# Output projection reworked to full-depth matmuls through an SBUF-to-SBUF regroup, run one batch group later, with routing scratch folded into the attention output buffer

A Trainium2 kernel in raw Bass, reviewed for correctness before it was run.

## The reference

~~~python
import numpy as np
import jax
import jax.numpy as jnp
def _softmax(x, axis=-1):
    return jax.nn.softmax(x, axis=axis)
def _gelu(x):
    return jax.nn.gelu(x, approximate=True)
def _silu(x):
    return jax.nn.silu(x)
def _sigmoid(x):
    return jax.nn.sigmoid(x)
def _layernorm(x, axis=-1, eps=1e-05):
    m = jnp.mean(x, axis=axis, keepdims=True)
    v = jnp.var(x, axis=axis, keepdims=True)
    return (x - m) / jnp.sqrt(v + eps)
def _scatter_add(tgt, idx, src, axis=0):
    return tgt.at[idx].add(src)
def _segment_sum(src, seg, n):
    return jax.ops.segment_sum(src, seg, n)
kernel_name = 'mk_recurrent_d1_jaxref_r8_28b398'
def setup_inputs(seed: int=0):
    np.random.seed(seed)
    _w = jnp.asarray
    def _L0_attn_setup():
        import jax, jax.numpy as jnp
        import numpy as np
        H = 16
        G = 4
        DIM = 128
        HD = DIM // H // G
        key = jax.random.key(seed)
        k1, k2, k3 = jax.random.split(key, 3)
        x = jax.random.normal(k1, (8, 512, DIM), dtype=jnp.float32)
        w_qkvw = jax.random.normal(k2, (DIM, 4 * DIM), dtype=jnp.float32) * 0.02
        w_out = jax.random.normal(k3, (DIM, DIM), dtype=jnp.float32) * 0.02
        return {'x': x, 'w_qkvw': w_qkvw, 'w_out': w_out}
    _L0_attn_in = _L0_attn_setup()
    def _L0_ffn_setup():
        import jax, jax.numpy as jnp
        import numpy as np
        B, S, D, F, E = (1, 128, 128, 512, 8)
        EPS = 1e-05
        def _sublayer(xs, g, b, W1e, b1e, W2e, b2e):
            mu = jnp.mean(xs, axis=-1, keepdims=True)
            var = jnp.mean(jnp.square(xs - mu), axis=-1, keepdims=True)
            h = (xs - mu) * jax.lax.rsqrt(var + EPS) * g + b
            return xs + jax.nn.relu(h @ W1e.T + b1e) @ W2e.T + b2e
        key = jax.random.key(seed)
        ks = jax.random.split(key, 4)
        x = jax.random.normal(ks[0], (B, S, D), jnp.float32)
        centroids = jax.random.normal(ks[1], (E, D), jnp.float32) * 0.1
        gamma = jnp.ones((E, D), jnp.float32)
        beta = jnp.zeros((E, D), jnp.float32)
        W1 = jax.random.normal(ks[2], (E, F, D), jnp.float32) * 0.02
        b1 = jnp.zeros((E, F), jnp.float32)
        W2 = jax.random.normal(ks[3], (E, D, F), jnp.float32) * 0.02
        b2 = jnp.zeros((E, D), jnp.float32)
        return {'x': x, 'centroids': centroids, 'gamma': gamma, 'beta': beta, 'W1': W1, 'b1': b1, 'W2': W2, 'b2': b2}
    _L0_ffn_in = _L0_ffn_setup()
    _d = {'L0_attn_x': _L0_attn_in['x'], 'L0_attn_w_qkvw': _L0_attn_in['w_qkvw'], 'L0_attn_w_out': _L0_attn_in['w_out'], 'L0_ffn_centroids': _L0_ffn_in['centroids'], 'L0_ffn_gamma': _L0_ffn_in['gamma'], 'L0_ffn_beta': _L0_ffn_in['beta'], 'L0_ffn_W1': _L0_ffn_in['W1'], 'L0_ffn_b1': _L0_ffn_in['b1'], 'L0_ffn_W2': _L0_ffn_in['W2'], 'L0_ffn_b2': _L0_ffn_in['b2']}
    _x0 = _d['L0_attn_x']
    _d['L0_attn_x'] = jax.random.normal(jax.random.fold_in(jax.random.key(seed), 1), (32, 256, 128), dtype=_x0.dtype)
    del _x0
    return _d
def reference(L0_attn_x, L0_attn_w_qkvw, L0_attn_w_out, L0_ffn_centroids, L0_ffn_gamma, L0_ffn_beta, L0_ffn_W1, L0_ffn_b1, L0_ffn_W2, L0_ffn_b2):
    def _L0_attn_ref(x, w_qkvw, w_out):
        import jax, jax.numpy as jnp
        import numpy as np
        H = 16
        G = 4
        DIM = 128
        HD = DIM // H // G
        B, S, dim = x.shape
        qkvw = x @ w_qkvw
        chunks = jnp.split(qkvw, G, axis=-1)
        subs = [jnp.split(t, G, axis=-1) for t in chunks]
        q = jnp.concatenate([subs[i][0] for i in range(4)], axis=0)
        k = jnp.concatenate([subs[i][1] for i in range(4)], axis=0)
        v = jnp.concatenate([subs[i][2] for i in range(4)], axis=0)
        w = jnp.concatenate([subs[i][3] for i in range(4)], axis=0)
        def shp(t):
            return t.reshape(B * G, H, -1, HD).swapaxes(1, 2)
        q, k, v = (shp(q), shp(k), shp(v))
        w = w.reshape(B * G, H, -1, HD)
        scale = HD ** (-0.5)
        scores = q @ k.swapaxes(-2, -1) * scale
        attn = jax.nn.softmax(scores, axis=-1)
        o = (attn @ v).swapaxes(1, 2).reshape(B, S, dim)
        return o * w.reshape(B, S, dim) @ w_out
    def _L0_ffn_ref(x, centroids, gamma, beta, W1, b1, W2, b2):
        import jax, jax.numpy as jnp
        import numpy as np
        B, S, D, F, E = (1, 128, 128, 512, 8)
        EPS = 1e-05
        def _sublayer(xs, g, b, W1e, b1e, W2e, b2e):
            mu = jnp.mean(xs, axis=-1, keepdims=True)
            var = jnp.mean(jnp.square(xs - mu), axis=-1, keepdims=True)
            h = (xs - mu) * jax.lax.rsqrt(var + EPS) * g + b
            return xs + jax.nn.relu(h @ W1e.T + b1e) @ W2e.T + b2e
        feats = x.reshape(-1, x.shape[-1])
        scores = jax.lax.stop_gradient(feats @ centroids.T)
        expert = jnp.argmax(scores, axis=1)
        onehot = jax.nn.one_hot(expert, E, dtype=feats.dtype)
        alpha = jax.nn.sigmoid(jnp.sum(feats * centroids[expert], axis=-1, keepdims=True))
        ys = jax.vmap(_sublayer, in_axes=(None, 0, 0, 0, 0, 0, 0))(feats, gamma, beta, W1, b1, W2, b2)
        y = jnp.einsum('te,etd->td', onehot, ys)
        out = alpha * y + (1.0 - alpha) * feats
        return out.reshape(x.shape)
    x = L0_attn_x
    xn = _layernorm(x, axis=-1)
    s = _L0_attn_ref(xn, L0_attn_w_qkvw, L0_attn_w_out)
    g = _silu(_L0_ffn_ref(xn, L0_ffn_centroids, L0_ffn_gamma, L0_ffn_beta, L0_ffn_W1, L0_ffn_b1, L0_ffn_W2, L0_ffn_b2))
    x = x + s * g
    return x
_drawn_inputs = setup_inputs
def setup_inputs(seed=0):
    import zlib
    import numpy as np
    out = dict(_drawn_inputs(seed))
    spreads = {'L0_ffn_gamma': (1.0, 0.6),
     'L0_ffn_beta': (0.0, 0.8),
     'L0_ffn_b1': (0.0, 0.8),
     'L0_ffn_b2': (0.0, 0.8)}
    factors = {'L0_attn_w_qkvw': 8.0,
     'L0_attn_w_out': 8.0,
     'L0_ffn_centroids': 8.0,
     'L0_ffn_W1': 8.0,
     'L0_ffn_W2': 8.0}
    for name, (base, spread) in spreads.items():
        noise = np.random.default_rng([zlib.crc32(name.encode()), seed]).standard_normal(out[name].shape)
        drawn = base * np.exp(spread * noise) if base else spread * noise
        out[name] = jnp.asarray(drawn.astype(out[name].dtype))
    for name, factor in factors.items():
        out[name] = (out[name] * factor).astype(out[name].dtype)
    return out
~~~

## The kernel before

This version passed the check below.

Parts that the change does not touch are left out, as marked.

~~~python
from contextlib import ExitStack
import concourse.bass as bass
from concourse import mybir
F32 = mybir.dt.float32
BF16 = mybir.dt.bfloat16
I32 = mybir.dt.int32
U32 = mybir.dt.uint32
ALU = mybir.AluOpType
ACT = mybir.ActivationFunctionType
AX_X = mybir.AxisListType.X
P = 128
D = 128
B, S = 32, 256
NT = B * S // P
H = 16
NI = 4
NR = 4
C = D // NI
NP = C // 2
SCALE = 2.0 ** -0.5
EPS = 1e-5
E = 8
F = 512
FC = F // P
FT = 72
FTL = FT + 4
W1C = F + FC
GT = 8
NG = NT // GT
NBG = 4
BGT = NT // NBG
HP = NP // 2
N = HP * H
SZ = H * N
NQ = 2 * NI
FFN_BGS = (1, 2)
PER_BG = FT // len(FFN_BGS)
FFN_STEPS = [5, 4] * 4
ZERO_DMAS = -(-FTL * D // SZ)
class Count:
# ... lines 41 to 47 left out
    def step(self, eng, ins):
        self.inc(ins)
        self.wait(eng)
    def turn(self, it, per):
        self.start, self.per, self.base = self.n, per, it * per
    def left(self, turns):
        assert self.n - self.start == self.per, (self.n - self.start, self.per)
        self.n, self.base = self.start + turns * self.per, 0
def work_uses(bg, last):
    uses = []
    for q in range(NQ):
        m = q // 2
        if q % 2 == 0 and (m < NI - 1 or not last):
            uses += [(q, "vw", bg * NI + m + 1, j) for j in range(2)]
        if q == 4 and not last:
            uses += [(q, "xT", bg + 1, j) for j in range(4)]
        if q % 2 == 1 and (m < 2 or not last):
            uses += [(q, "qk", bg * NI + m + 2, j) for j in range(2)]
        if q == NQ - 1:
            uses += [(NQ, "oT", bg, j) for j in range(4)]
    return uses
def program(nc, x, w_qkvw, w_out, centroids, gamma, beta, W1, b1, W2, b2, out):
    with ExitStack() as ctx:
        def sb(name, shape, dt=F32):
            return ctx.enter_context(nc.sbuf_tensor(name, shape, dt))
        def sem(name):
            return ctx.enter_context(nc.semaphore(name))
        xs_dram = nc.dram_tensor("xs_dram", [FTL * P, D], F32, kind="Internal").ap()
        y_dram = nc.dram_tensor("y_dram", [FT * P, D], F32, kind="Internal").ap()
        xf = x.rearrange("b s d -> (b s) d")
        outf = out.rearrange("b s d -> (b s) d")
        A = sb("A", [P, SZ])
        Bb = sb("Bb", [P, SZ])
        EXY = sb("EXY", [P, 2, 3, SZ])
        QK = sb("QK", [P, 2, 2, 2, NP, H])
        VW = sb("VW", [P, 2, 2, 2, NP, H])
        x_bg = sb("x_bg", [P, BGT, D])
        xnT = sb("xnT", [P, BGT * P])
        OO = sb("OO", [P, 2 * H * D])
        O = OO[:, 0:H * D].rearrange("p (h c) -> p h c", h=H)
        OT = OO[:, H * D:]
        xhat = sb("xhat", [P, NT * D])
        s_all = xhat
        WW = sb("WW", [P, E * W1C + E * F])
        W1s = WW[:, 0:E * W1C]
        W2s = WW[:, E * W1C:]
        f_all = WW[:, 0:NT * D]
        w1slot = sb("w1slot", [P, 2, W1C])
        xs = sb("xs", [P, 2, D])
        xsT = sb("xsT", [P, 2, P])
        hT = sb("hT", [P, 2, FC, P])
        ysb = sb("ysb", [P, 2, D])
        wq = sb("wq", [P, NI * NR * C])
        wo = sb("wo", [P, NI, D])
        ident = sb("ident", [P, P])
        perm = sb("perm", [P, P])
        tri = sb("tri", [P, P], BF16)
        onesb = sb("onesb", [P, P], BF16)
        ones = sb("ones", [1, P])
        eps = sb("eps", [P, 1])
        b2row = sb("b2row", [1, E * D])
        small = sb("small", [3 * E + E * FC, D])
        smallT = sb("smallT", [P, 3 * E + E * FC])
        cT, gT, bT = (smallT[:, E * n:E * n + E] for n in range(3))
        b1T = smallT[:, 3 * E:]
        RS = sb("RS", [P, NT])
        NM = sb("NM", [P, NT])
        alpha = sb("alpha", [P, NT])
        slot = sb("slot", [P, NT], U32)
        ids = sb("ids", [P, FTL], I32)
        st = sb("st", [P, GT, 6])
        mv = sb("mv", [P, GT, 2])
        dev = sb("dev", [P, GT])
        rs = sb("rs", [P, GT])
        nm = sb("nm", [P, GT])
        rden = sb("rden", [P, N])
        idle = sb("idle", [P, 1])
        osb = sb("osb", [P, 2, N])
        rt = sb("rt", [P, 8, NT])
        r8 = sb("r8", [P, 8, E])
        tot_i = sb("tot_i", [P, E], I32)
        tile_no = sb("tile_no", [P, FTL])
        ids_f = sb("ids_f", [P, FTL])
        flat = EXY[:, :, :, :].rearrange("p a b n -> p (a b n)")
        w1raw = flat[:, 0:E * F].rearrange("p (m d) -> p m d", d=D)
        w2raw = flat[:, E * F:2 * E * F].rearrange("p (e f) -> p e f", f=F)
        x_st = flat[:, 8192:10240].rearrange("p (s k d) -> p s k d", s=2, k=GT)
        xn_st = flat[:, 10240:12288].rearrange("p (s k d) -> p s k d", s=2, k=GT)
        xnT_g = A[:, 0:GT * P]
        zeros = Bb
        scores = OO[:, 0:512].rearrange("p (t e) -> p t e", e=E)
        eq = OO[:, 512:1024].rearrange("p (t e) -> p t e", e=E)
        oh = OO[:, 1024:1536].rearrange("p (t e) -> p t e", e=E)
        cum = [OO[:, 1536 + 512 * n:2048 + 512 * n].rearrange("p (t e) -> p t e", e=E) for n in range(2)]
        ohb = sb("ohb", [P, NT * E], BF16)
        bank = [ctx.enter_context(nc.psum_tensor(f"bank{n}", [P, 512], F32)) for n in range(8)]
        work = bank[0:2]
        sums = bank[2:4]
        hT_ps, xsT_ps, y_ps, out_ps = bank[4:8]
        small_in, w_in, wraw_in = sem("small_in"), sem("w_in"), sem("wraw_in")
        x_in = [sem("x_in0"), sem("x_in1")]
        zeroed, scattered, gathered = sem("zeroed"), sem("scattered"), sem("gathered")
        consts, dve_own = sem("consts"), sem("dve_own")
        pool_own = sem("pool_own")
        smallT_ps, smallT_ready = sem("smallT_ps"), sem("smallT_ready")
        var1, dev1 = sem("var_ready"), sem("dev_ready")
        xn_ready, xnT_ps, xnT_sb = sem("xn_ready"), sem("xnT_ps"), sem("xnT_sb")
        sc_ps, sc_ready = sem("sc_ps"), sem("sc_ready")
        oh_ready, prefix_ps, mx_ready, emx_ready = sem("oh_ready"), sem("prefix_ps"), sem("mx_ready"), sem("emx_ready")
        route_ready, xhat_ready = sem("route_ready"), sem("xhat_ready")
        wT_ps, wT_ready, b1_ps, w1_ready = sem("wT_ps"), sem("wT_ready"), sem("b1_ps"), sem("w1_ready")
        xbg_in, xnb_ready = sem("xbg_in"), sem("xnb_ready")
        filled = {k: sem(k + "_ps") for k in ("qk", "vw", "xT", "oT")}
        ready = {k: sem(k + "_ready") for k in ("qk", "vw", "xT", "oT")}
        s_ready, exp_ready = sem("s_ready"), sem("exp_ready")
        ev0_ready, ev1_ready = sem("ev0_ready"), sem("ev1_ready")
        sum_ready, f_ready = sem("sum_ready"), sem("f_ready")
        proj_ps, proj_ready = sem("proj_ps"), sem("proj_ready")
        xs_in = [sem("xs_in0"), sem("xs_in1")]
        w1_in = [sem("w1_in0"), sem("w1_in1")]
        y_out = [sem("y_out0"), sem("y_out1")]
        xsT_full, xsT_ready = sem("xsT_full"), sem("xsT_ready")
        h_full, h_ready = sem("h_full"), sem("h_ready")
        y_full, y_ready = sem("y_full"), sem("y_ready")
        fx_in = [sem("fx_in0"), sem("fx_in1")]
        fxn_ready, z_ready, g_ready, res_ready = sem("fxn_ready"), sem("z_ready"), sem("g_ready"), sem("res_ready")
        res_out = [sem("res_out0"), sem("res_out1")]
        block = ctx.enter_context(nc.Block())
        def bgs(eng, body):
            body(0, None)
            with eng.Fori(0, len(FFN_BGS)) as turn:
                body(turn + FFN_BGS[0], turn)
            body(NBG - 1, None)
        def ffn_tiles(turn):
            k, steps = 0, []
            for n in FFN_STEPS:
                steps.append([(turn * PER_BG + k + j, turn * (PER_BG // 2), k + j) for j in range(n)])
                k += n
            return steps
        NF = 4 * D
# ... lines 188 to 190 left out
        fin_r = [Bb[:, (2 + n) * NF:(3 + n) * NF] for n in range(2)]
        def fin_rows(ap, bg, i):
            t0 = i * BGT + bg * 4
            return ap[bass.ds(t0 * P, NF // D * P), :].rearrange("(k p) d -> p k d", p=P)
        @block.sync
        def _(sp):
            def load_x(g, s):
                sp.dma_start(x_st[:, s], xf[bass.ds(g * (GT * P), GT * P), :].rearrange("(k p) d -> p k d", p=P))\
                    .then_inc(x_in[s], 16)
            load_x(0, 0)
            load_x(1, 1)
            sp.dma_start(wq[:, :], w_qkvw).then_inc(w_in, 16)
            for i in range(NI):
                sp.dma_start(wo[C * i:C * i + C, :, :], w_out.rearrange("(j c) n -> c j n", c=C)).then_inc(w_in, 16)
            sp.dma_start(b2row[:, :], b2.rearrange("(a e) d -> a (e d)", a=1)).then_inc(w_in, 16)
            with sp.Fori(0, NG // 2 - 1) as it:
                for s in range(2):
                    sp.wait_ge(xn_ready, it * 2 + s + 1)
                    load_x(it * 2 + s + 2, s)
            def load_bg(bg):
                for k in range(0, BGT, GT):
                    sp.dma_start(x_bg[:, k:k + GT, :], xf[bass.ds(bg * (BGT * P) + k * P, GT * P), :]
                                 .rearrange("(k p) d -> p k d", p=P)).then_inc(xbg_in, 16)
            load_bg(0)
            def load_xs(k, half, j):
                sp.dma_start(xs[:, j % 2, :], xs_dram[bass.ds(k * P, P), :]).then_inc(xs_in[j % 2], 16)
            def load_w1(k, half, j):
                e = sp.value_load(ids[0:1, bass.ds(k, 1)], min_val=0, max_val=E - 1)
                sp.dma_start(w1slot[:, j % 2, :], W1s[:, bass.ds(e * W1C, W1C)]).then_inc(w1_in[j % 2], 16)
            for s in range(2):
                sp.sem_inc(y_out[s], 16)
                sp.sem_inc(res_out[s], 16)
            def body(bg, turn):
                if turn is None and bg == NBG - 1:
                    return
                sp.wait_ge(filled["xT"], bg * 4 + 4)
                load_bg(bg + 1)
                if turn is None:
                    sp.wait_ge(route_ready, 2)
                    sp.wait_ge(w1_ready, 1)
                    sp.wait_ge(scattered, 16 * NT)
                    for k in range(2):
                        load_xs(k, 0, k)
                        load_w1(k, 0, k)
                    for k in range(2, 4):
                        sp.wait_ge(xsT_full, k - 1)
                        load_xs(k, 0, k)
                    sp.wait_ge(h_ready, FC)
                    load_w1(2, 0, 2)
                    return
                for steps in ffn_tiles(turn):
                    for k, half, j in steps:
                        sp.wait_ge(xsT_full, k + 3)
                        load_xs(k + 4, half, j + 4)
                        sp.wait_ge(h_ready, (k + 2) * FC)
                        load_w1(k + 3, half, j + 3)
                        sp.wait_ge(y_ready, k + 2)
                        sp.dma_start(y_dram[bass.ds(k * P, P), :], ysb[:, j % 2, :]).then_inc(y_out[j % 2], 16)
            bgs(sp, body)
            def load_fin(bg, i):
                sp.dma_start(fin_x[i % 2].rearrange("p (k d) -> p k d", d=D), fin_rows(xf, bg, i))\
                    .then_inc(fx_in[i % 2], 16)
            def store_fin(bg, i):
                sp.wait_ge(res_ready, bg * NI + i + 1)
                sp.dma_start(fin_rows(outf, bg, i), fin_r[i % 2].rearrange("p (k d) -> p k d", d=D))\
                    .then_inc(res_out[i % 2], 16)
            sp.wait_ge(f_ready, NBG * NQ)
            load_fin(0, 0)
            load_fin(0, 1)
# ... lines 260 to 267 left out
            for s in range(2):
                sp.wait_ge(res_out[s], 16 * (1 + NBG * NI // 2))
        @block.gpsimd
        def _(pool):
# ... lines 272 to 285 left out
            pool.iota(tile_no[:, :], [[1, FTL]], base=0, channel_multiplier=0,
                      allow_small_or_imprecise_dtypes=True).then_inc(consts, 1)
            own.step(pool, pool.memset(zeros[:, :], 0.0))
            flat_xs = xs_dram.rearrange("(p r) d -> p (r d)", p=P)
# ... lines 290 to 297 left out
            for t in range(NT):
                pool.indirect_dma_start(out=xs_dram, out_offset=bass.IndirectOffsetOnAxis(ap=slot[:, t:t + 1], axis=0),
                                        in_=xhat[:, t * D:(t + 1) * D], in_offset=None).then_inc(scattered, 16)
            def ev1(n, q):
                if q % 2 == 0:
                    pool.wait_ge(ready["vw"], n + 2)
                pool.wait_ge(exp_ready, n + 1)
                if not (isinstance(n, int) and n < 2):
# ... lines 306 to 312 left out
            ev1(0, 0)
            def body(bg, turn):
                last = turn is None and bg == NBG - 1
                for q in range(NQ):
# ... lines 317 to 331 left out
        def _(act):
            for n, w in enumerate((centroids, gamma, beta)):
                act.dma_start(small[E * n:E * n + E, :], w).then_inc(small_in, 16)
            act.dma_start(small[3 * E:, :], b1.rearrange("e (c f) -> (e c) f", c=FC)).then_inc(small_in, 16)
            act.dma_start(w1raw, W1.rearrange("e (c p) d -> p (e c) d", p=P)).then_inc(wraw_in, 16)
            act.dma_start(w2raw, W2.rearrange("e n f -> n e f")).then_inc(wraw_in, 16)
            act.wait_ge(smallT_ps, 1)
            act.activation(smallT[:, :], work[0][:, 0:3 * E + E * FC], ACT.Copy).then_inc(smallT_ready, 1)
            def group(g, s, first):
                act.wait_ge(var1, g * 2 + 1)
                act.activation(dev[:, :], mv[:, :, 1], ACT.Sqrt, bias=eps[:, 0:1]).then_inc(dev1, 1)
                for j in range(2):
                    act.wait_ge(xnT_ps, g * 2 + j + 1)
                    if j == 0 and not first:
                        act.wait_ge(sc_ps, g)
                    act.activation(xnT_g[:, 512 * j:512 * j + 512], work[j][:, :], ACT.Copy).then_inc(xnT_sb, 1)
                act.wait_ge(var1, g * 2 + 2)
                act.activation(dev[:, :], mv[:, :, 1], ACT.Sqrt, bias=eps[:, 0:1]).then_inc(dev1, 1)
                act.wait_ge(sc_ps, g + 1)
                act.activation(scores[:, bass.ds(g * GT, GT), :].rearrange("p t e -> p (t e)"), out_ps[:, 0:GT * E],
                               ACT.Copy).then_inc(sc_ready, 1)
            act.wait_ge(consts, 7)
            group(0, 0, True)
            group(1, 1, False)
            with act.Fori(1, NG // 2) as it:
                for s in range(2):
                    group(it * 2 + s, s, False)
            act.wait_ge(mx_ready, 1)
            act.activation(rt[:, 2, :], rt[:, 0, :], ACT.Exp, scale=-1.0).then_inc(emx_ready, 1)
            for u in range(2 * E):
                act.wait_ge(wT_ps, u + 1)
                e = u % E
                dst = W1s[:, e * W1C:e * W1C + F] if u < E else W2s[:, e * F:(e + 1) * F]
                act.activation(dst, work[u % 2][:, :], ACT.Copy).then_inc(wT_ready, 1)
            def normalise(bg):
                act.wait_ge(xbg_in, (bg + 1) * (16 * BGT // GT))
                for k in range(BGT):
                    t = bg * BGT + k
                    ins = act.activation(x_bg[:, k, :], x_bg[:, k, :], ACT.Identity, scale=RS[:, bass.ds(t, 1)],
                                         bias=NM[:, bass.ds(t, 1)])
                ins.then_inc(xnb_ready, 1)
            def evac(kind, n, j, u):
                per = 2 if kind in ("qk", "vw") else 4
                act.wait_ge(filled[kind], n * per + j + 1)
                src = work[u % 2]
                if kind == "xT":
                    if j == 0 and not isinstance(n, int) or isinstance(n, int) and n:
                        act.wait_ge(filled["vw"], n * 2 * NI)
                    tok = xnT[:, :].rearrange("p (h b a) -> p b h a", h=H, a=H)
                    dst = tok[:, 2 * j:2 * j + 2, :, :]
                    src = src[:, :].rearrange("p (b h a) -> p b h a", b=2, h=H)
                elif kind == "oT":
                    if not isinstance(n, int) or n:
                        act.wait_ge(proj_ps, n * NI)
                    dst = OT.rearrange("p (m h a) -> p h m a", h=H, a=4)[:, 4 * j:4 * j + 4, :, :]
                    src = src[:, :].rearrange("p (h m a) -> p h m a", h=4, a=4)
                else:
                    parity = evac.parity
                    if not isinstance(n, int) or n >= 2:
                        act.wait_ge(s_ready if kind == "qk" else f_ready, n * 2 - 2)
                    buf = QK if kind == "qk" else VW
                    hh = H // 2
                    dst = buf[:, parity, :, :, :, hh * j:hh * j + hh].rearrange("p d r c h -> p d (r c) h")
                    src = src[:, :].rearrange("p (h rc d) -> p d rc h", h=hh, d=2)
                act.activation(dst, src, ACT.Copy).then_inc(ready[kind], 1)
            def exp(n, q):
                act.wait_ge(s_ready, n + 1)
                if not (isinstance(n, int) and n < 2):
                    act.wait_ge(sum_ready, n - 1)
                act.activation(EXY[:, q % 2, 0, :], A[:, :], ACT.Exp, scale=SCALE).then_inc(exp_ready, 1)
            def evac_xsT(k, j):
                act.wait_ge(xsT_full, k + 1)
                if not (isinstance(k, int) and k < 2):
                    act.wait_ge(h_full, k - 1)
                act.activation(xsT[:, j % 2, :], xsT_ps[:, 0:P], ACT.Copy).then_inc(xsT_ready, 1)
            def relu(k, j):
                act.wait_ge(h_full, k + 1)
                if not (isinstance(k, int) and k < 2):
                    act.wait_ge(y_full, k)
                for c in range(FC):
                    act.activation(hT[:, j % 2, c, :], hT_ps[:, c * P:(c + 1) * P], ACT.Relu,
                                   bias=w1slot[:, j % 2, F + c:F + c + 1]).then_inc(h_ready, 1)
            def evac_y(k, half, j):
                act.wait_ge(y_full, k + 2)
                act.wait_ge(y_out[j % 2], (half + j // 2 + 1) * 16)
                act.activation(ysb[:, j % 2, :], y_ps[:, 0:D], ACT.Copy).then_inc(y_ready, 1)
            act.sem_inc(y_ready, 1)
            normalise(0)
            for j in range(4):
                evac("xT", 0, j, j)
            for n, (kind, c) in enumerate((("qk", 0), ("vw", 0), ("qk", 1))):
                for j in range(2):
                    evac.parity = c % 2
                    evac(kind, c, j, 2 * n + j)
            act.wait_ge(wT_ps, 2 * E)
            exp(0, 0)
            exp(1, 1)
            def body(bg, turn):
                last = turn is None and bg == NBG - 1
                uses = work_uses(bg, last)
                ffn = ffn_tiles(turn) if turn is not None else [[]] * NQ
                for q in range(NQ + 1):
                    for u, (qq, kind, n, j) in enumerate(uses):
                        if qq == q:
                            evac.parity = {0: 1, 1: 0, 2: 0, 3: 1, 4: 1, 5: 0, 6: 0, 7: 1}.get(q)
                            evac(kind, n, j, u)
                    if q == NQ:
                        if turn is None and not last:
                            act.wait_ge(scattered, 16 * NT)
                        for i in range(NI):
                            w = bg * NI + i
                            act.wait_ge(proj_ps, w + 1)
                            act.activation(s_all[:, bass.ds(w * 512, 512)], out_ps[:, :], ACT.Copy)\
                                .then_inc(proj_ready, 1)
                        break
                    for k, half, j in ffn[q]:
                        evac_xsT(k + 2, j + 2)
                        relu(k + 1, j + 1)
                        evac_y(k, half, j)
                    if q == 2 and not last:
                        normalise(bg + 1)
                    if not last or q < NQ - 2:
                        exp(bg * NQ + q + 2, q)
                if turn is None and not last:
                    evac_xsT(0, 0)
                    evac_xsT(1, 1)
                    relu(0, 0)
            bgs(act, body)
            with act.Fori(0, NBG) as bg:
                for i in range(NI):
                    act.wait_ge(fx_in[i % 2], (bg * 2 + i // 2 + 1) * 16)
                    for k in range(4):
                        t = bg * 4 + i * BGT + k
                        ins = act.activation(fin_n[i % 2][:, k * D:(k + 1) * D], fin_x[i % 2][:, k * D:(k + 1) * D],
                                             ACT.Identity, scale=RS[:, bass.ds(t, 1)], bias=NM[:, bass.ds(t, 1)])
                    ins.then_inc(fxn_ready, 1)
                    act.wait_ge(z_ready, bg * NI + i + 1)
                    act.activation(fin_z[i % 2], fin_z[i % 2], ACT.Silu).then_inc(g_ready, 1)
        @block.tensor
        def _(pe):
            pe.wait_ge(consts, 7)
            pe.wait_ge(small_in, 64)
            rows = 3 * E + E * FC
            pe.transpose(work[0][:, 0:rows], small[:, :], ident[0:rows, 0:rows]).then_inc(smallT_ps, 1)
            pe.wait_ge(smallT_ready, 1)
            def group(g, s, first):
                pe.wait_ge(xn_ready, g + 1)
                for j in range(2):
# ... lines 480 to 498 left out
            pe.matmul(sums[0][:, :], tri[:, :], ohb[:, :], start=True, stop=True)
            pe.matmul(sums[1][:, :], onesb[:, :], ohb[:, :], start=True, stop=True).then_inc(prefix_ps, 1)
            pe.wait_ge(wraw_in, 32)
            pe.wait_ge(xnT_sb, 2 * NG)
# ... lines 503 to 535 left out
            def copied(kind, n, j):
                per = 2 if kind in ("qk", "vw") else 4
                pe.wait_ge(ready[kind], n * per + j + 1)
            def sum_keys(n, q):
                pe.wait_ge(ev0_ready, n + 1)
                pe.wait_ge(ev1_ready, n + 1)
                if not (isinstance(n, int) and n < 2):
                    pe.wait_ge(f_ready, n - 1)
                for g in range(H):
# ... lines 545 to 547 left out
            def ffn_transpose(k, half, j):
                pe.wait_ge(xs_in[j % 2], (half + j // 2 + 1) * 16)
                if not (isinstance(k, int) and k < 1):
                    pe.wait_ge(xsT_ready, k)
                pe.transpose(xsT_ps[:, 0:P], xs[:, j % 2, :], ident[:, :]).then_inc(xsT_full, 1)
            def ffn_up(k, half, j):
                pe.wait_ge(w1_in[j % 2], (half + j // 2 + 1) * 16)
                pe.wait_ge(xsT_ready, k + 1)
                if not (isinstance(k, int) and k < 1):
                    pe.wait_ge(h_ready, k * FC)
                for c in range(FC):
                    ins = pe.matmul(hT_ps[:, c * P:(c + 1) * P], w1slot[:, j % 2, c * P:(c + 1) * P],
                                    xsT[:, j % 2, :], start=True, stop=True)
                ins.then_inc(h_full, 1)
            def ffn_down(k, half, j):
                e = pe.value_load(ids[0:1, bass.ds(k, 1)], min_val=0, max_val=E - 1)
                pe.wait_ge(y_ready, k + 1)
                pe.matmul(y_ps[:, 0:D], ones[:, :], b2row[:, bass.ds(e * D, D)], start=True, stop=False)
                pe.wait_ge(h_ready, (k + 1) * FC)
                for c in range(FC):
                    ins = pe.matmul(y_ps[:, 0:D], hT[:, j % 2, c, :], W2s[:, bass.ds(e * F + c * P, D)],
                                    start=False, stop=(c == FC - 1))
                ins.then_inc(y_full, 1)
            pe.sem_inc(y_full, 1)
            pe.wait_ge(wT_ready, 2 * E)
            pe.wait_ge(w_in, 16 * (2 + NI))
            for j in range(4):
                if j >= 2:
                    copied("xT", 0, j - 2)
                fill("xT", 0, j, j)
            copied("xT", 0, 3)
            for n, (kind, c) in enumerate((("qk", 0), ("vw", 0), ("qk", 1))):
                for j in range(2):
                    if n:
                        copied(*(("qk", 0), ("vw", 0))[n - 1], j)
                    fill.i = c % NI
                    fill(kind, c, j, 2 * n + j)
            sum_ready_first = 0
            sum_keys(sum_ready_first, 0)
            def body(bg, turn):
                last = turn is None and bg == NBG - 1
                uses = work_uses(bg, last)
                if isinstance(bg, int) and bg == 0:
                    before = [("qk", 1, 0), ("qk", 1, 1)]
                else:
                    before = [("oT", bg - 1, 2), ("oT", bg - 1, 3)]
                before += [(kind, n, j) for _, kind, n, j in uses]
                ffn = ffn_tiles(turn) if turn is not None else [[]] * NQ
                for q in range(NQ + 1):
                    for u, (qq, kind, n, j) in enumerate(uses):
                        if qq == q:
                            if kind in ("qk", "vw"):
                                fill.i = (q // 2 + (1 if kind == "vw" else 2)) % NI
                                if fill.i == 0 and j == 0:
                                    pe.wait_ge(ready["xT"], bg * 4 + 8)
                            copied(*before[u])
                            fill(kind, n, j, u)
                    if q == NQ:
                        for i in range(NI):
                            w = bg * NI + i
                            if i == 0:
                                pe.wait_ge(ready["oT"], bg * 4 + 4)
                            if not (isinstance(w, int) and w < 1):
                                pe.wait_ge(proj_ready, w)
                            ot = OT[C * i:C * i + C, :].rearrange("c (j b m) -> c j b m", j=4, b=4)
                            for b in range(4):
                                for j in range(4):
                                    ins = pe.matmul(out_ps[:, b * D:(b + 1) * D], ot[:, j, b, :],
                                                    wo[C * i:C * i + C, j, :], start=(j == 0), stop=(j == 3))
                            ins.then_inc(proj_ps, 1)
                        break
                    for k, half, j in ffn[q]:
                        ffn_transpose(k + 2, half, j + 2)
                        ffn_up(k + 1, half, j + 1)
                        ffn_down(k, half, j)
                    if not last or q < NQ - 1:
                        sum_keys(bg * NQ + q + 1, q + 1)
                if turn is None and not last:
                    ffn_transpose(0, 0, 0)
                    ffn_transpose(1, 0, 1)
                    ffn_up(0, 0, 0)
            bgs(pe, body)
        @block.vector
        def _(dve):
            own = Count(dve_own)
            def group(g, s, it, first):
                dve.wait_ge(x_in[s], (it + 1) * 16)
                for half in range(2):
# ... lines 636 to 677 left out
            for e in range(E):
                own.inc(dve.tensor_tensor(oh[:, :, e], eq[:, :, e], taken, ALU.is_gt))
                own.step(dve, dve.tensor_tensor(taken, taken, eq[:, :, e], ALU.max))
            dve.tensor_copy(ohb[:, :], oh.rearrange("p t e -> p (t e)")).then_inc(oh_ready, 1)
            dve.wait_ge(prefix_ps, 1)
            in_tile = sums[0][:, :].rearrange("p (t e) -> p t e", e=E)
# ... lines 684 to 708 left out
            own.step(dve, dve.tensor_reduce(rt[:, 3, :], eq, AX_X, ALU.add))
            dve.tensor_copy(slot[:, :], rt[:, 3, :]).then_inc(route_ready, 1)
            own.step(dve, dve.tensor_scalar(ids_f[:, :], tile_no[:, :], ends[:, 0:1], None, ALU.is_ge))
            for e in range(1, E - 1):
                own.step(dve, dve.scalar_tensor_tensor(out=ids_f[:, :], in0=tile_no[:, :], scalar=ends[:, e:e + 1],
                                                       in1=ids_f[:, :], op0=ALU.is_ge, op1=ALU.add))
            dve.tensor_copy(ids[:, :], ids_f[:, :]).then_inc(route_ready, 1)
            dve.wait_ge(emx_ready, 1)
            own.step(dve, dve.tensor_scalar(rt[:, 4, :], emx, 1.0, None, ALU.add))
# ... lines 718 to 722 left out
            for e in range(E):
                ins = dve.tensor_scalar(w1v[:, e, 0:F], w1v[:, e, 0:F], gT[:, e:e + 1], None, ALU.mult)
            ins.then_inc(w1_ready, 1)
            def view(t):
                return t.rearrange("p (g r h) -> p g r h", g=H, h=H)
# ... lines 728 to 731 left out
            def scores_of(n, q):
                m, p0 = (q // 2) % 2, HP * (q % 2)
                if q % 2 == 0:
                    dve.wait_ge(ready["qk"], n + 2)
                if not (isinstance(n, int) and n == 0):
                    dve.wait_ge(exp_ready, n)
# ... lines 738 to 748 left out
            def ev0(n, q):
                m, p0 = (q // 2) % 2, HP * (q % 2)
                if q % 2 == 0:
                    dve.wait_ge(ready["vw"], n + 2)
                dve.wait_ge(exp_ready, n + 1)
                if not (isinstance(n, int) and n < 2):
# ... lines 755 to 757 left out
            def finish(bg, q):
# ... lines 759 to 763 left out
                own.step(dve, dve.tensor_tensor(osb[:, :, :], bank_[:, N:3 * N].rearrange("p (d n) -> p d n", d=2),
                                                rden[:, :].unsqueeze(1).broadcast_to([P, 2, N]), ALU.mult))
                if q == 0 and not isinstance(bg, int) or q == 0 and bg:
                    dve.wait_ge(filled["oT"], bg * 4)
                dst = O[:, :, i * C + 2 * p0:i * C + 2 * p0 + 2 * HP].rearrange("p h (r d) -> p d r h", d=2)
                dve.tensor_tensor(dst, osb[:, :, :].rearrange("p d (r h) -> p d r h", h=H),
# ... lines 770 to 773 left out
            ev0(0, 0)
            def body(bg, turn):
                last = turn is None and bg == NBG - 1
                for q in range(NQ):
                    if not last or q < NQ - 2:
                        scores_of(bg * NQ + q + 2, (q + 2) % NQ)
                    if not last or q < NQ - 1:
                        ev0(bg * NQ + q + 1, (q + 1) % NQ)
                    finish(bg, q)
            per = NQ * (2 + 4 + 2)
            body(0, None)
            with dve.Fori(0, len(FFN_BGS)) as turn:
                own.turn(turn, NQ * 8)
                body(turn + FFN_BGS[0], turn)
            own.left(len(FFN_BGS))
            body(NBG - 1, None)
            dve.wait_ge(gathered, 16 * NT)
            dve.wait_ge(proj_ready, NBG * NI)
            with dve.Fori(0, NBG) as bg:
                own.turn(bg, NI)
                for i in range(NI):
                    w = bg * NI + i
                    dve.wait_ge(fxn_ready, w + 1)
                    for k in range(4):
                        t = bg * 4 + i * BGT + k
                        ins = dve.scalar_tensor_tensor(
                            out=fin_z[i % 2][:, k * D:(k + 1) * D], in0=f_all[:, bass.ds(t * D, D)],
                            scalar=alpha[:, bass.ds(t, 1)], in1=fin_n[i % 2][:, k * D:(k + 1) * D],
                            op0=ALU.mult, op1=ALU.add)
                    ins.then_inc(z_ready, 1)
                    dve.wait_ge(g_ready, w + 1)
                    own.step(dve, dve.tensor_tensor(fin_z[i % 2], fin_z[i % 2], s_all[:, bass.ds(w * NF, NF)], ALU.mult))
                    dve.wait_ge(res_out[i % 2], (bg * 2 + i // 2 + 1) * 16)
                    dve.tensor_tensor(fin_r[i % 2], fin_z[i % 2], fin_x[i % 2], ALU.add).then_inc(res_ready, 1)
            own.left(NBG)
INS = ['L0_attn_x', 'L0_attn_w_qkvw', 'L0_attn_w_out', 'L0_ffn_centroids', 'L0_ffn_gamma', 'L0_ffn_beta',
       'L0_ffn_W1', 'L0_ffn_b1', 'L0_ffn_W2', 'L0_ffn_b2']
def kernel(**inputs):
# ... lines 812 to 816 left out
    for name in INS:
        a = np.ascontiguousarray(inputs[name])
        arrays[f"in_{name}"] = a
        args.append(nc.dram_tensor(f"in_{name}", a.shape, mybir.dt.from_np(a.dtype), kind="ExternalInput").ap())
    out = nc.dram_tensor("out", inputs["L0_attn_x"].shape, F32, kind="ExternalOutput").ap()
# ... lines 822 to 825 left out
~~~

## The change

The output projection used sixteen K=32 matmuls per chunk, so only a quarter of the array's rows did work. The new version regroups `OT` into `OJ` with DMAs issued from ScalarE. Each output block then becomes one K=128 matmul against a plain `[P, D]` copy of `w_out`. The projection of a batch group moves to step `q == 1` of the next group so that the regroup hides behind attention work, and `small`, `rt`, `ohb`, `tile_no` and `ids_f` move into `OO` to pay for `OJ`.

~~~diff
--- before.py
+++ after.py
@@ -83,8 +83,9 @@
         VW = sb("VW", [P, 2, 2, 2, NP, H])
         x_bg = sb("x_bg", [P, BGT, D])
         xnT = sb("xnT", [P, BGT * P])
         OO = sb("OO", [P, 2 * H * D])
+        OJ = sb("OJ", [P, NI, 4 * P])
         O = OO[:, 0:H * D].rearrange("p (h c) -> p h c", h=H)
         OT = OO[:, H * D:]
         xhat = sb("xhat", [P, NT * D])
         s_all = xhat
@@ -97,17 +98,17 @@
         xsT = sb("xsT", [P, 2, P])
         hT = sb("hT", [P, 2, FC, P])
         ysb = sb("ysb", [P, 2, D])
         wq = sb("wq", [P, NI * NR * C])
-        wo = sb("wo", [P, NI, D])
+        wo = sb("wo", [P, D])
         ident = sb("ident", [P, P])
         perm = sb("perm", [P, P])
         tri = sb("tri", [P, P], BF16)
         onesb = sb("onesb", [P, P], BF16)
         ones = sb("ones", [1, P])
         eps = sb("eps", [P, 1])
         b2row = sb("b2row", [1, E * D])
-        small = sb("small", [3 * E + E * FC, D])
+        small = OO[0:3 * E + E * FC, 3136:3136 + D]
         smallT = sb("smallT", [P, 3 * E + E * FC])
         cT, gT, bT = (smallT[:, E * n:E * n + E] for n in range(3))
         b1T = smallT[:, 3 * E:]
         RS = sb("RS", [P, NT])
@@ -122,13 +123,11 @@
         nm = sb("nm", [P, GT])
         rden = sb("rden", [P, N])
         idle = sb("idle", [P, 1])
         osb = sb("osb", [P, 2, N])
-        rt = sb("rt", [P, 8, NT])
         r8 = sb("r8", [P, 8, E])
         tot_i = sb("tot_i", [P, E], I32)
-        tile_no = sb("tile_no", [P, FTL])
-        ids_f = sb("ids_f", [P, FTL])
+        tile_no, ids_f = OO[:, 3264:3264 + FTL], OO[:, 3392:3392 + FTL]
         flat = EXY[:, :, :, :].rearrange("p a b n -> p (a b n)")
         w1raw = flat[:, 0:E * F].rearrange("p (m d) -> p m d", d=D)
         w2raw = flat[:, E * F:2 * E * F].rearrange("p (e f) -> p e f", f=F)
         x_st = flat[:, 8192:10240].rearrange("p (s k d) -> p s k d", s=2, k=GT)
@@ -138,9 +137,10 @@
         scores = OO[:, 0:512].rearrange("p (t e) -> p t e", e=E)
         eq = OO[:, 512:1024].rearrange("p (t e) -> p t e", e=E)
         oh = OO[:, 1024:1536].rearrange("p (t e) -> p t e", e=E)
         cum = [OO[:, 1536 + 512 * n:2048 + 512 * n].rearrange("p (t e) -> p t e", e=E) for n in range(2)]
-        ohb = sb("ohb", [P, NT * E], BF16)
+        rt = OO[:, 2560:2560 + 5 * NT].rearrange("p (n t) -> p n t", n=5)
+        ohb = OO[:, 2880:3136].bitcast(BF16)
         bank = [ctx.enter_context(nc.psum_tensor(f"bank{n}", [P, 512], F32)) for n in range(8)]
         work = bank[0:2]
         sums = bank[2:4]
         hT_ps, xsT_ps, y_ps, out_ps = bank[4:8]
@@ -161,9 +161,9 @@
         ready = {k: sem(k + "_ready") for k in ("qk", "vw", "xT", "oT")}
         s_ready, exp_ready = sem("s_ready"), sem("exp_ready")
         ev0_ready, ev1_ready = sem("ev0_ready"), sem("ev1_ready")
         sum_ready, f_ready = sem("sum_ready"), sem("f_ready")
-        proj_ps, proj_ready = sem("proj_ps"), sem("proj_ready")
+        proj_ps, proj_ready, oj_in = sem("proj_ps"), sem("proj_ready"), sem("oj_in")
         xs_in = [sem("xs_in0"), sem("xs_in1")]
         w1_in = [sem("w1_in0"), sem("w1_in1")]
         y_out = [sem("y_out0"), sem("y_out1")]
         xsT_full, xsT_ready = sem("xsT_full"), sem("xsT_ready")
@@ -199,10 +199,9 @@
                     .then_inc(x_in[s], 16)
             load_x(0, 0)
             load_x(1, 1)
             sp.dma_start(wq[:, :], w_qkvw).then_inc(w_in, 16)
-            for i in range(NI):
-                sp.dma_start(wo[C * i:C * i + C, :, :], w_out.rearrange("(j c) n -> c j n", c=C)).then_inc(w_in, 16)
+            sp.dma_start(wo[:, :], w_out).then_inc(w_in, 16)
             sp.dma_start(b2row[:, :], b2.rearrange("(a e) d -> a (e d)", a=1)).then_inc(w_in, 16)
             with sp.Fori(0, NG // 2 - 1) as it:
                 for s in range(2):
                     sp.wait_ge(xn_ready, it * 2 + s + 1)
@@ -381,9 +380,9 @@
                     dst = tok[:, 2 * j:2 * j + 2, :, :]
                     src = src[:, :].rearrange("p (b h a) -> p b h a", b=2, h=H)
                 elif kind == "oT":
                     if not isinstance(n, int) or n:
-                        act.wait_ge(proj_ps, n * NI)
+                        act.wait_ge(oj_in, n * (16 * NI * 4))
                     dst = OT.rearrange("p (m h a) -> p h m a", h=H, a=4)[:, 4 * j:4 * j + 4, :, :]
                     src = src[:, :].rearrange("p (h m a) -> p h m a", h=4, a=4)
                 else:
                     parity = evac.parity
@@ -415,8 +414,9 @@
                 act.wait_ge(y_full, k + 2)
                 act.wait_ge(y_out[j % 2], (half + j // 2 + 1) * 16)
                 act.activation(ysb[:, j % 2, :], y_ps[:, 0:D], ACT.Copy).then_inc(y_ready, 1)
             act.sem_inc(y_ready, 1)
+            act.sem_inc(proj_ready, 1)
             normalise(0)
             for j in range(4):
                 evac("xT", 0, j, j)
             for n, (kind, c) in enumerate((("qk", 0), ("vw", 0), ("qk", 1))):
@@ -425,26 +425,36 @@
                     evac(kind, c, j, 2 * n + j)
             act.wait_ge(wT_ps, 2 * E)
             exp(0, 0)
             exp(1, 1)
+            def evac_proj(bg):
+                act.wait_ge(scattered, 16 * NT)
+                for i in range(NI):
+                    w = bg * NI + i
+                    act.wait_ge(proj_ps, w + 1)
+                    act.activation(s_all[:, bass.ds(w * 512, 512)], out_ps[:, :], ACT.Copy).then_inc(proj_ready, 1)
             def body(bg, turn):
-                last = turn is None and bg == NBG - 1
+                first, last = turn is None and bg == 0, turn is None and bg == NBG - 1
                 uses = work_uses(bg, last)
                 ffn = ffn_tiles(turn) if turn is not None else [[]] * NQ
                 for q in range(NQ + 1):
                     for u, (qq, kind, n, j) in enumerate(uses):
                         if qq == q:
                             evac.parity = {0: 1, 1: 0, 2: 0, 3: 1, 4: 1, 5: 0, 6: 0, 7: 1}.get(q)
                             evac(kind, n, j, u)
                     if q == NQ:
-                        if turn is None and not last:
-                            act.wait_ge(scattered, 16 * NT)
+                        act.wait_ge(ready["oT"], bg * 4 + 4)
+                        if not isinstance(bg, int) or bg:
+                            act.wait_ge(proj_ps, bg * NI)
                         for i in range(NI):
-                            w = bg * NI + i
-                            act.wait_ge(proj_ps, w + 1)
-                            act.activation(s_all[:, bass.ds(w * 512, 512)], out_ps[:, :], ACT.Copy)\
-                                .then_inc(proj_ready, 1)
+                            for j in range(4):
+                                act.dma_start(OJ[C * j:C * j + C, i, :],
+                                              OT[C * i:C * i + C, 4 * P * j:4 * P * (j + 1)]).then_inc(oj_in, 16)
+                        if last:
+                            evac_proj(bg)
                         break
+                    if q == 1 and not first:
+                        evac_proj(bg - 1)
                     for k, half, j in ffn[q]:
                         evac_xsT(k + 2, j + 2)
                         relu(k + 1, j + 1)
                         evac_y(k, half, j)
@@ -569,9 +579,9 @@
                                     start=False, stop=(c == FC - 1))
                 ins.then_inc(y_full, 1)
             pe.sem_inc(y_full, 1)
             pe.wait_ge(wT_ready, 2 * E)
-            pe.wait_ge(w_in, 16 * (2 + NI))
+            pe.wait_ge(w_in, 16 * 3)
             for j in range(4):
                 if j >= 2:
                     copied("xT", 0, j - 2)
                 fill("xT", 0, j, j)
@@ -583,10 +593,20 @@
                     fill.i = c % NI
                     fill(kind, c, j, 2 * n + j)
             sum_ready_first = 0
             sum_keys(sum_ready_first, 0)
+            def project(bg):
+                pe.wait_ge(w1_ready, 1)
+                for i in range(NI):
+                    w = bg * NI + i
+                    pe.wait_ge(oj_in, bg * (16 * NI * 4) + 16 * 4 * (i + 1))
+                    pe.wait_ge(proj_ready, w + 1)
+                    for b in range(4):
+                        ins = pe.matmul(out_ps[:, b * D:(b + 1) * D], OJ[:, i, b * P:(b + 1) * P], wo[:, :],
+                                        start=True, stop=True)
+                    ins.then_inc(proj_ps, 1)
             def body(bg, turn):
-                last = turn is None and bg == NBG - 1
+                first, last = turn is None and bg == 0, turn is None and bg == NBG - 1
                 uses = work_uses(bg, last)
                 if isinstance(bg, int) and bg == 0:
                     before = [("qk", 1, 0), ("qk", 1, 1)]
                 else:
@@ -602,21 +622,13 @@
                                     pe.wait_ge(ready["xT"], bg * 4 + 8)
                             copied(*before[u])
                             fill(kind, n, j, u)
                     if q == NQ:
-                        for i in range(NI):
-                            w = bg * NI + i
-                            if i == 0:
-                                pe.wait_ge(ready["oT"], bg * 4 + 4)
-                            if not (isinstance(w, int) and w < 1):
-                                pe.wait_ge(proj_ready, w)
-                            ot = OT[C * i:C * i + C, :].rearrange("c (j b m) -> c j b m", j=4, b=4)
-                            for b in range(4):
-                                for j in range(4):
-                                    ins = pe.matmul(out_ps[:, b * D:(b + 1) * D], ot[:, j, b, :],
-                                                    wo[C * i:C * i + C, j, :], start=(j == 0), stop=(j == 3))
-                            ins.then_inc(proj_ps, 1)
+                        if last:
+                            project(bg)
                         break
+                    if q == 1 and not first:
+                        project(bg - 1)
                     for k, half, j in ffn[q]:
                         ffn_transpose(k + 2, half, j + 2)
                         ffn_up(k + 1, half, j + 1)
                         ffn_down(k, half, j)
@@ -787,9 +799,9 @@
                 body(turn + FFN_BGS[0], turn)
             own.left(len(FFN_BGS))
             body(NBG - 1, None)
             dve.wait_ge(gathered, 16 * NT)
-            dve.wait_ge(proj_ready, NBG * NI)
+            dve.wait_ge(proj_ready, NBG * NI + 1)
             with dve.Fori(0, NBG) as bg:
                 own.turn(bg, NI)
                 for i in range(NI):
                     w = bg * NI + i
~~~

## The check

The check is the build for the chip, then a run in the instruction-level simulator with its race detector on. The run must end, and the outputs must be finite and agree with the reference within bounds. The ways it can end:

A. it passes
B. a data race: two accesses to the same memory (SBUF, PSUM or DRAM) that nothing orders, a PSUM bank conflict among them
C. a semaphore race: a wait that different increments can meet, or an increment or clear that is not ordered with a wait and can change what the wait sees
D. deadlock or hang: instructions wait on each other for ever, whether the build finds the cycle, the simulator stops, or the run times out
E. NaN or inf turns up in an output or on the way
F. wrong values: finite, but they differ from the reference by more than the check allows
G. a read of memory that was never written or still holds another tile's data, or an access out of bounds
H. the build refuses the kernel: no space, an operand or instruction that the hardware rules do not allow, or a check of the builder such as low-precision accumulation
I. the chip stops the program with an error

## The review, before the run

**`oj_in`, the new DMA semaphore (least trusted).** At `q == NQ` ScalarE issues 16 DMAs per batch group (`NI` × 4 values of `j`). Each carries `.then_inc(oj_in, 16)`, and no wait stands between them. One group therefore adds 256, with all 16 DMAs possibly in flight together.

PE reads in four steps through `pe.wait_ge(oj_in, bg * (16 * NI * 4) + 16 * 4 * (i + 1))`, that is at 64, 128, 192 and 256 above the base. Only the last is the full total of what was issued.

The value 64 is meant to say that the four DMAs for `i = 0` have landed. It can equally be met by partial increments from any of the sixteen. Each DMA here spans 32 partitions and is spread over several DMA engines. The Trainium skill's DMA page says that completion is not FIFO per issuing engine, and that DMAs in flight on one semaphore can satisfy a wait meant for an earlier one. The matmul on `OJ[:, 0, ...]` is then not ordered behind its writers.

The rest of the visible kernel avoids this shape:
- `x_in`, `xs_in`, `w1_in`, `fx_in`, `y_out` and `res_out` are each split by slot.
- `small_in`, `wraw_in`, `w_in`, `scattered` and `xbg_in` are waited on only at the total issued so far. `wraw_in` is waited at 32 although W1 alone could start earlier.

The other use, `act.wait_ge(oj_in, n * (16 * NI * 4))` before `OT` is rewritten, is a full total and is sound.

**`OJ` and `OT` reuse.** The DMAs read `OT` after `act.wait_ge(ready["oT"], bg * 4 + 4)`. They overwrite `OJ` after `act.wait_ge(proj_ps, bg * NI)`, when PE has finished the previous group. Safe.

**Index map.** `OJ[32j+c, i, b*128+m]` is `OT[32i+c, j*512+b*128+m]`. The old sum over `j` used `wo[32i+c, j] = w_out[32j+c]`. The new `wo` row `32j+c` is the same row, so the values agree. All 128 partitions and 512 columns of every `i` are written.

**`proj_ps`, `proj_ready`, `out_ps`.** `act.sem_inc(proj_ready, 1)` shifts the count by one. PE waits `w + 1`, so evacuation `w - 1` is done before bank 7 is overwritten. The total is 1 + 16 = 17, matching DVE's `NBG * NI + 1`. The four `start=True` matmuls use disjoint columns and never accumulate.

**Call order.** PE and ScalarE both handle groups 0, 1 and 2 at `q == 1` of bodies 1, 2 and 3, and group 3 at the end of body 3. On both engines the `q == 1` fills or evacuations come first, and the DMAs PE needs were issued in the previous body. No wait cycle found.

**Scratch in `OO`.** `rt` takes 2560–2879, `ohb` 2880–3135, `small` 3136–3263, `tile_no` 3264–3339 and `ids_f` 3392–3467. These are disjoint from each other and from `cum`, which ends at 2560. The first `OT` write waits for `filled["oT"]`, which lies behind DVE's attention work and so behind routing; `cum[1]` already relied on this. `small` is released through `smallT_ps`. The visible rows of `rt` are 0, 2, 3 and 4, which fit in five. `ohb` is 256 fp32 words, or 512 bf16 elements.

**Space.** `OJ` adds 8192 bytes and the trims return about 5728. My total is about 212.3 KB per partition against about 212,800 usable. Tight, but it fits.

**`w_in`.** Three DMAs remain and the wait is 48, the full total.

**`s_all` over `xhat`.** `evac_proj` waits for `scattered` at its full count first. Safe.

The partial waits on `oj_in` stay open. The run survives only if the detector treats DMAs of one queue as completing in order. The same fault could instead be reported as a data race on `OJ`.

Chances: A 19%, B 10%, C 61%, D 2%, E 1%, F 2%, G 1%, H 3%, I 1%.

Forecast: C

## The result

The version failed with a semaphore race.

~~~text
SemaphoreRace: PE (I-4703) waits for semaphore $148 oj_in >= 64, which can be met by Activation (I-2307) (incremented it to 16), Activation (I-2308) (incremented it to 32), Activation (I-2309) (incremented it to 48), Activation (I-2310) (incremented it to 64) and also by Activation (I-2319) (incremented it to 208), Activation (I-2320) (incremented it to 224), Activation (I-2321) (incremented it to 240), Activation (I-2322) (incremented it to 256): on hardware the wait may pass after either.
~~~

## The repair

A later version passed the same check. Against the failing version:

~~~diff
--- before.py
+++ after.py
@@ -592,19 +592,19 @@
                         copied(*(("qk", 0), ("vw", 0))[n - 1], j)
                     fill.i = c % NI
                     fill(kind, c, j, 2 * n + j)
             sum_ready_first = 0
             sum_keys(sum_ready_first, 0)
             def project(bg):
                 pe.wait_ge(w1_ready, 1)
                 for i in range(NI):
                     w = bg * NI + i
-                    pe.wait_ge(oj_in, bg * (16 * NI * 4) + 16 * 4 * (i + 1))
+                    pe.wait_ge(oj_in, bg * (16 * NI * 4) + 16 * NI * 4)
                     pe.wait_ge(proj_ready, w + 1)
                     for b in range(4):
                         ins = pe.matmul(out_ps[:, b * D:(b + 1) * D], OJ[:, i, b * P:(b + 1) * P], wo[:, :],
                                         start=True, stop=True)
                     ins.then_inc(proj_ps, 1)
             def body(bg, turn):
                 first, last = turn is None and bg == 0, turn is None and bg == NBG - 1
                 uses = work_uses(bg, last)
                 if isinstance(bg, int) and bg == 0:
~~~

## Why

**The fault.** At `q == NQ` ScalarE issues the regroup copies in two nested loops, `for i in range(NI):` and `for j in range(4):`. Each copy ends in `.then_inc(oj_in, 16)`. That is 4 × 4 = 16 DMAs and 256 counts per batch group, and ScalarE waits for none of them between issues.

PE consumes the result in quarters with `pe.wait_ge(oj_in, bg * (16 * NI * 4) + 16 * 4 * (i + 1))`. For the first group the four thresholds are 64, 128, 192 and 256. The value 64 is meant to say that the four DMAs writing `OJ[:, 0, :]` are done. A semaphore holds only a sum, and any of the sixteen DMAs in flight can supply it.

**The message.** Thresholds have the form 256·bg + 64·(i + 1), so `oj_in >= 64` arises only for bg = 0 and i = 0. This is the first wait on `oj_in` in `project`, reached at `q == 1` of the first loop trip.

I-2307 to I-2322 is sixteen instruction numbers, and the counts in the message run from 16 to 256, which is one group of copies. In issue order the first four, up to 64, are `i = 0`. The last four, 208 to 256, are `i = 3`. The tool says the wait may pass after either, so the `i = 0` matmuls are not ordered behind the DMAs that fill their operand.

The thresholds 128 and 192 have the same form. The message reports only the first, and no run shows the others separately.

**The repair.** One line changes. The threshold becomes `bg * (16 * NI * 4) + 16 * NI * 4`, which no longer depends on `i`. For the first group it is 256, the sum of everything that can have been issued by then.

Nothing later can help to reach it. ScalarE issues the next group's copies only after `act.wait_ge(proj_ps, bg * NI)`, and those `proj_ps` increments follow PE's waits of the previous group. So 256 means all sixteen DMAs have landed, and each later group repeats this 256 higher.

This cures the fault and does not merely silence the check. Every matmul on `OJ` is now behind the completion of all sixteen writes of its group to `OJ`. The wait for `i = 1` to `3` repeats a condition that is already met. The price is that the first chunk can no longer start before the last regroup DMA lands. No timing is shown, so its cost is unknown. One semaphore per `i`, each awaited at its own full total of 64 per group, would keep the early start, with ScalarE's wait before `OT` is rewritten then covering all four (not run).

**What has nothing to do with it.** The repair leaves the rest of the change alone, and the later version passed. That covers the index map of `OJ` and `wo`, the scratch moved into `OO`, the move of `project` and `evac_proj` to `q == 1`, the offset of one in `proj_ready`, and the `w_in` wait of `16 * 3`. The other wait on the same semaphore, `act.wait_ge(oj_in, n * (16 * NI * 4))`, was already a full total and is unchanged.

**Not settled.** The message lists the first four and last four DMAs but not the middle eight. Whether the tool shortens the list or has a reason to leave them out is not shown. Whether the failing version would have given wrong values in the simulator is not shown either.

## On a chip

It could do harm on a chip: the Trainium skill's DMA page says that each participating engine adds its own +1, that completion is not FIFO per issuing engine, and that stale data was observed on trn2 when two DMAs in flight shared a semaphore. Each copy here spans 32 partitions, so by that page's rule it runs on 16 engines, and 64 counts can be gathered from many unfinished copies. PE could then multiply `OJ` bytes not yet written or left from the previous group; no chip run of this kernel is shown.

## The review in hindsight

The forecast was right, and the tool named the wait that the review had put first. The deciding step was to list what was in flight at once: "One group therefore adds 256, with all 16 DMAs possibly in flight together." Set against thresholds of 64, 128, 192 and 256, this showed that "Only the last is the full total of what was issued."

The second useful step was to compare with the rest of the kernel. Its other DMA semaphores, as far as their waits are printed, are either split by slot, as `xs_in` and `w1_in` are, or awaited only at a full total, as `wraw_in` is at 32. The new waits broke a habit the passing version had kept.

The review also separated the two waits on `oj_in` and cleared the one at `n * (16 * NI * 4)`, which the repair leaves untouched. Its checks of the index map, the counts, the space and the call order are consistent with the later pass, since none of those lines changed. No real flaw in the argument shows up.

## What to carry to other kernels

When a change sends several DMAs onto one semaphore with no wait between them, add up all that can have been issued by the time of each wait, earlier batches included, and compare that sum with the wait's threshold. A threshold below the sum does not say which DMA has landed if the DMAs left uncounted were issued with no wait for the counted ones, even if all were issued in order from one engine. Wait for the full total, and check that the next batch cannot be issued until that wait has passed, as `proj_ps` ensures here, or until the engine that issues it has itself waited for that full total. If an early start on part of the data matters, the skill's DMA page advises one semaphore per slot in flight.
